# A change to a kernel

A Trainium2 kernel in raw Bass. Each change is traced through the code before it is run; then its result is given, and at the end why.

## The inputs

From the reference program:

~~~python
kernel_name = 'mk_dlrm_tower_d1_rec_r8_c8d6f2'
~~~

The reference program's inputs, by name, type and shape:

~~~text
r_gnn_feature: float32 [1024, 128]
ids: int32 [1024, 33]
tbl_0: float32 [1250, 128]
tbl_1: float32 [1000, 128]
tbl_2: float32 [125000, 128]
tbl_3: float32 [1250, 128]
tbl_4: float32 [1000, 128]
tbl_5: float32 [1250, 128]
tbl_6: float32 [1000, 128]
tbl_7: float32 [1000, 128]
tbl_8: float32 [12500, 128]
tbl_9: float32 [1000, 128]
tbl_10: float32 [1250, 128]
tbl_11: float32 [1000, 128]
tbl_12: float32 [1250, 128]
tbl_13: float32 [1250, 128]
tbl_14: float32 [1250, 128]
tbl_15: float32 [1000, 128]
tbl_16: float32 [1250, 128]
tbl_17: float32 [1250, 128]
tbl_18: float32 [12500, 128]
tbl_19: float32 [1000, 128]
tbl_20: float32 [1250, 128]
tbl_21: float32 [1000, 128]
tbl_22: float32 [1000, 128]
tbl_23: float32 [12500, 128]
tbl_24: float32 [1250, 128]
tbl_25: float32 [1250, 128]
tbl_26: float32 [12500, 128]
tbl_27: float32 [12500, 128]
tbl_28: float32 [1000, 128]
tbl_29: float32 [1000, 128]
tbl_30: float32 [1000, 128]
tbl_31: float32 [12500, 128]
tbl_32: float32 [12500, 128]
W_top1: float32 [384, 512]
b_top1: float32 [512]
W_top2: float32 [512, 256]
b_top2: float32 [256]
W_top3: float32 [256, 1]
L0_rec_attn_W: float32 [128, 128]
L0_rec_attn_b: float32 [128]
~~~

## The kernel

This version passes the check below. Lines that stand in the diff are not repeated here, as marked.

~~~python
import concourse.bass as bass
from concourse import mybir
from contextlib import ExitStack
BATCH, FIELDS, DIM, GNN = 1024, 33, 128, 128
VOCAB = [1250, 1000, 125000, 1250, 1000, 1250, 1000, 1000, 12500, 1000, 1250, 1000, 1250, 1250, 1250, 1000, 1250,
         1250, 12500, 1000, 1250, 1000, 1000, 12500, 1250, 1250, 12500, 12500, 1000, 1000, 1000, 12500, 12500]
HIDDEN1, HIDDEN2 = 512, 256
def dlrm_tower_kernel(nc, gnn_t, ids, tables, w_top1, b_top1, w_top2, b_top2, w_top3, attn_w_t, attn_b, out):
    fp32, fp32r, int32, uint32 = mybir.dt.float32, mybir.dt.float32r, mybir.dt.int32, mybir.dt.uint32
    ALU, ACT, AX = mybir.AluOpType, mybir.ActivationFunctionType, mybir.AxisListType
    P = 128
    TILES = BATCH // P
    SHIFTS = (FIELDS - 1) // 2
    PAIRS = SHIFTS * FIELDS
    HALF = PAIRS // 2
    WRAPPED = FIELDS + SHIFTS
    GROUPS, QUADS = 4, P // 4
    ITERS = QUADS // 2
    ROWS = 2 * GROUPS
    UNITS = ROWS // 2
    FINAL = 16
    FSTEPS = P // FINAL
    CHUNK = FINAL // 2
# ... lines 24 to 34 stand in the diff
        def sb(name, shape, dt=fp32):
            return ctx.enter_context(nc.sbuf_tensor(name, shape, dt))
        def sem(name):
# ... lines 38 to 46 stand in the diff
        zeros = sb("zeros", [P, GROUPS])
        weights = sb("weights", [P, FIELDS * (WRAPPED + 1)])
        weight_parts = sb("weight_parts", [P, FIELDS, PARTS], fp32r)
        weights_t = sb("weights_t", [P, EVEN, P], fp32r)
        field_parts = sb("field_parts", [P, 2, CHUNK, DIM], fp32r)
        weighted = sb("weighted", [P, FINAL, FIELDS])
# ... lines 53 to 58 stand in the diff
        w3 = sb("w3", [P, HIDDEN2 // P])
        b1 = sb("b1", [P, HIDDEN1 // P])
        b2 = sb("b2", [P, HIDDEN2 // P])
        neg_max = sb("neg_max", [P, 2])
# ... lines 63 to 69 stand in the diff
        index_loaded = sem("index_loaded")
        consts_loaded = sem("consts_loaded")
        tower_loaded = sem("tower_loaded")
        gathered = sem("gathered")
# ... lines 74 to 90 stand in the diff
        softmax_step = sem("softmax_step")
        parts_ready = sem("parts_ready")
        weights_filled = sem("weights_filled")
        weights_copied = sem("weights_copied")
        final_filled = sem("final_filled")
        final_multiplied = sem("final_multiplied")
        final_summed = sem("final_summed")
        ONE = 1
        fields_filled = sem("fields_filled")
        fields_copied = sem("fields_copied")
# ... lines 101 to 111 stand in the diff
        def wait_apart(eng, *waits):
            for semaphore, value in waits:
                eng.wait_ge(semaphore, value)
            eng.sem_inc(waits_passed, 1)
        block = ctx.enter_context(nc.Block())
        @block.sync
        def _(sp):
# ... lines 119 to 125 stand in the diff
                        for part, source in enumerate((raw_scratch, low_scratch, raw_scratch)):
                            src = source[bass.ds(P * T + FINAL * k + CHUNK * c, CHUNK), :, :]
                            dst = field_parts[part * FIELDS:(part + 1) * FIELDS, c, :, :].bitcast(fp32)
                            sp.dma_start(dst, src.rearrange("b j d -> j b d")).then_inc(parts_loaded[c], 16)
# ... lines 130 to 137 stand in the diff
                if has_prev:
                    load_parts(T - 1)
                if has_next:
                    store_rows(T + 1)
            load_index(0)
            sp.dma_start(attn_w[:, :], attn_w_t).then_inc(consts_loaded, 16)
            sp.dma_start(attn_bias[:, :], attn_b).then_inc(consts_loaded, 16)
            sp.dma_start(gnn[:, :], gnn_t).then_inc(consts_loaded, 16)
            sp.dma_start(w1[:, :, :], w_top1.rearrange("(k p) n -> p k n", p=P)).then_inc(tower_loaded, 16)
            sp.dma_start(w2[:, :, :], w_top2.rearrange("(k p) n -> p k n", p=P)).then_inc(tower_loaded, 16)
            sp.dma_start(w3[:, :], w_top3).then_inc(tower_loaded, 16)
            sp.dma_start(b1[:, :], b_top1).then_inc(tower_loaded, 16)
            sp.dma_start(b2[:, :], b_top2).then_inc(tower_loaded, 16)
            store_rows(0)
            tile(0, False, True)
# ... lines 153 to 160 stand in the diff
        def _(pool):
            def gather(T, f):
                if f == 0:
                    wait(pool, index_loaded, 16 * (T + 1))
                    if not (isinstance(T, int) and T == 0):
                        wait_apart(pool, (fields_filled, TGROUPS * T), (raw_stored, 16 * T),
                                   (low_made, LOW_PART_STEPS * T))
# ... lines 168 to 178 stand in the diff
                                      gnn[:, bass.ts(T, P)].rearrange("p (g t) -> p g t", g=GROUPS)
                                      [:, :, bass.ds(t, 1)].rearrange("p g o -> p (g o)")).then_inc(gnn_col_ready, 1)
# ... lines 181 to 193 stand in the diff
            nc.gpsimd.memset(zeros[:, :], 0.0)
            nc.gpsimd.memset(gnn_col[:, :, :, :], 0.0).then_inc(ident_zeroed, 1)
            pool.wait_ge(ident_zeroed, 2)
            nc.gpsimd.affine_select(out=ident[:, :], in_=ident[:, :], compare_op=ALU.not_equal, fill=1.0, base=0,
                                    pattern=[[-1, P]], channel_multiplier=1).then_inc(ident_made, 1)
            pool.wait_ge(consts_loaded, 48)
            tile(0, True)
            with pool.Fori(1, TILES - 1) as T:
                tile(T, True)
            tile(TILES - 1, False)
        @block.vector
        def _(dve):
            def wrap_fields(T):
                dve.wait_ge(fields_copied, TGROUPS * (T + 1))
                f = fields[:, bass.ds(T % 2, 1), :, :].rearrange("p o b f -> p (o b) f")
# ... lines 209 to 257 stand in the diff
                f = fields[:, bass.ds(T % 2, 1), bass.ds(FINAL * k, FINAL), 0:FIELDS].rearrange(
# ... lines 259 to 265 stand in the diff
                                        ALU.add).then_inc(final_summed, 1)
            def tile(T, has_prev, has_next):
# ... lines 268 to 311 stand in the diff
                act.wait_ge(neg_max_ready, T + 1)
                at = weights[:, :].rearrange("p (i w) -> p w i", w=WRAPPED + 1)[:, 1:1 + SHIFTS, :]
                nc.scalar.activation(at.rearrange("p (c k) i -> p c k i", c=2),
                                     scores_psum[:, :, 0:HALF].rearrange("p c (k i) -> p c k i", i=FIELDS),
                                     ACT.Exp, bias=neg_max[:, 1:2], accum_out=total[:, 0:1]).then_inc(exp_done, 1)
            def copy_weights(T, m):
                n = min(4, FIELDS - 4 * m)
                act.wait_ge(weights_filled, TGROUPS * T + m + 1)
                nc.scalar.activation(weights_t[0:PARTS, 4 * m:4 * m + n, :],
                                     side_psum[0:PARTS, m % 2, 0:n * P].rearrange("p (i b) -> p i b", b=P),
                                     ACT.Copy).then_inc(weights_copied, 1)
            def copy_fields(T, m):
                n = min(4, FIELDS - 4 * m)
                act.wait_ge(fields_filled, TGROUPS * T + m + 1)
# ... lines 326 to 417 stand in the diff
                    if not (isinstance(T, int) and T <= 1):
                        pe.wait_ge(final_multiplied, FSTEPS * (T - 1) + ONE)
                    else:
                        wait(pe, fields_copied, TGROUPS * T)
                elif m >= 2:
                    pe.wait_ge(fields_copied, TGROUPS * T + m - 1)
                for f in range(4 * m, min(4 * m + 4, FIELDS)):
                    last = nc.tensor.transpose(side_psum[:, m % 2, (f - 4 * m) * P:(f - 4 * m + 1) * P],
                                               rows[:, f, :], ident[:, :])
                last.then_inc(fields_filled, 1)
            def final(T, k):
                step = FSTEPS * T + k
                pe.wait_ge(weights_copied, TGROUPS * (T + 1))
                pe.wait_ge(final_multiplied, step + ONE)
                for c in range(2):
                    pe.wait_ge(parts_loaded[c], 48 * (step + 1))
                    for b in range(CHUNK):
                        at = weights_t[0:PARTS, :, bass.ds(FINAL * k + CHUNK * c + b, 1)].rearrange("p i o -> p (i o)")
# ... lines 436 to 512 stand in the diff
    from concourse.bass_utils import run_bass_kernel_spmd
    nc = bacc.Bacc("TRN2", target_bir_lowering=False, num_devices=1)
    arrays = {}
    def dram(name, array):
        array = np.ascontiguousarray(array)
        arrays[name] = array
        return nc.dram_tensor(name, array.shape, mybir.dt.from_np(array.dtype), kind="ExternalInput").ap()
    def columns(vector):
        return np.asarray(vector).reshape(-1, 128).T
    out = nc.dram_tensor("out", (BATCH, 1), mybir.dt.float32, kind="ExternalOutput").ap()
    dlrm_tower_kernel(
        nc,
        gnn_t=dram("gnn_t", np.asarray(inputs["r_gnn_feature"]).T),
        ids=dram("ids", inputs["ids"]),
        tables=[dram(f"tbl_{f}", inputs[f"tbl_{f}"]) for f in range(FIELDS)],
        w_top1=dram("w_top1", inputs["W_top1"]),
        b_top1=dram("b_top1", columns(inputs["b_top1"])),
        w_top2=dram("w_top2", inputs["W_top2"]),
        b_top2=dram("b_top2", columns(inputs["b_top2"])),
        w_top3=dram("w_top3", columns(inputs["W_top3"])),
        attn_w_t=dram("attn_w_t", np.asarray(inputs["L0_rec_attn_W"]).T),
        attn_b=dram("attn_b", np.asarray(inputs["L0_rec_attn_b"]).reshape(-1, 1)),
        out=out)
    got = run_bass_kernel_spmd(nc, [arrays], core_ids=[0])
    return got.results[0]["out"]
~~~

## The check

Each version is built for the chip and then run in the instruction-level simulator with its race detector on. The run must end, and the outputs must be finite and agree with the reference within bounds. A version can fail by a data race, a semaphore race, a deadlock, NaN or inf, wrong values, a read of memory that it has not written, or a refusal by the build. The simulator fills memory that was never written with NaN and refuses most reads of bytes that still belong to an earlier tile.

## Change 1, to the kernel above

~~~diff
--- before.py
+++ after.py
@@ -24,11 +24,13 @@
     EVEN = FIELDS + 1
     PARTS = 3 * FIELDS
     TGROUPS = (FIELDS + 3) // 4
-    LOW_PART_STEPS = 4
-    LOW_D = DIM // LOW_PART_STEPS
+    SPLIT = UNITS - 1
+    LOW_PART_STEPS = 3
+    LOW_FIELDS = FIELDS // LOW_PART_STEPS
+    STEP_SLOTS = 8
     U_WEIGHTS, U_FINAL, U_NEXT = 2, 3, 3 + FSTEPS
     GATHERS = FIELDS // U_NEXT
-    assert GATHERS * U_NEXT == FIELDS and U_NEXT + 1 + LOW_PART_STEPS == ITERS
+    assert GATHERS * U_NEXT == FIELDS and U_NEXT + 2 + LOW_PART_STEPS == ITERS
     low_scratch = nc.dram_tensor("low_scratch", (BATCH, FIELDS, DIM), fp32).ap()
     raw_scratch = nc.dram_tensor("raw_scratch", (BATCH, FIELDS, DIM), fp32).ap()
     with ExitStack() as ctx:
@@ -38,9 +40,11 @@
             return ctx.enter_context(nc.semaphore(name))
         index = sb("index", [P, FIELDS], int32)
         rows = sb("rows", [P, FIELDS, DIM])
-        low = sb("low", [P, FIELDS, DIM])
+        low = sb("low", [P, 2, LOW_FIELDS, DIM])
         fields = sb("fields", [P, 2, P, WRAPPED])
         inner = sb("inner", [P, UNITS, 2, PAIRS])
+        inner_high = sb("inner_high", [P, SPLIT, 2, PAIRS], fp32r)
+        inner_low = sb("inner_low", [P, SPLIT, 2, PAIRS], fp32r)
         fm = sb("fm", [P, 2, GROUPS, PAIRS])
         gnn = sb("gnn", [P, BATCH])
         gnn_col = sb("gnn_col", [P, 2, GROUPS, QUADS])
@@ -53,6 +57,8 @@
         attn_out = sb("attn_out", [P, BATCH])
         ident = sb("ident", [P, P])
         attn_w = sb("attn_w", [P, GNN])
+        attn_w_high = sb("attn_w_high", [P, GNN], fp32r)
+        attn_w_low = sb("attn_w_low", [P, GNN], fp32r)
         attn_bias = sb("attn_bias", [P, 1])
         w1 = sb("w1", [P, 3, HIDDEN1])
         w2 = sb("w2", [P, HIDDEN1 // P, HIDDEN2])
@@ -63,7 +69,7 @@
         total = sb("total", [P, 2])
         result = sb("result", [1, BATCH])
         h1 = fields[:, :, :, :].rearrange("p a b f -> p (a b f)")[:, 0:4 * BATCH].rearrange("p (m b) -> p m b", m=4)
-        h2 = low[:, :, :].rearrange("p f d -> p (f d)")[:, 0:2 * BATCH].rearrange("p (m b) -> p m b", m=2)
+        h2 = rows[:, :, :].rearrange("p f d -> p (f d)")[:, 0:2 * BATCH].rearrange("p (m b) -> p m b", m=2)
         main_psum = ctx.enter_context(nc.psum_tensor("main_psum", [P, 2, 2, 512], fp32))
         scores_psum = ctx.enter_context(nc.psum_tensor("scores_psum", [P, 2, 512], fp32))
         side_psum = ctx.enter_context(nc.psum_tensor("side_psum", [P, 2, 512], fp32))
@@ -74,17 +80,21 @@
         raw_stored = sem("raw_stored")
         low_stored = sem("low_stored")
         parts_loaded = [sem(f"parts_loaded{c}") for c in range(2)]
+        last_parts_loaded = [sem(f"last_parts_loaded{c}") for c in range(STEP_SLOTS)]
         stored = sem("stored")
         ident_zeroed = sem("ident_zeroed")
         ident_made = sem("ident_made")
         buffers_cleared = sem("buffers_cleared")
-        products_ready = sem("products_ready")
+        full_ready = sem("full_ready")
+        staged = sem("staged")
+        high_made = sem("high_made")
+        split_ready = sem("split_ready")
+        attn_w_split = sem("attn_w_split")
         main_done = sem("main_done")
         relu_done = sem("relu_done")
         gnn_col_cleared = sem("gnn_col_cleared")
         gnn_col_ready = sem("gnn_col_ready")
-        quad_scored = sem("quad_scored")
-        scores_ready = sem("scores_ready")
+        scored = sem("scored")
         max_ready = sem("max_ready")
         neg_max_ready = sem("neg_max_ready")
         exp_done = sem("exp_done")
@@ -101,11 +111,20 @@
         fields_wrapped = sem("fields_wrapped")
         low_masked = sem("low_masked")
         low_made = sem("low_made")
-        scaled = sem("scaled")
+        w1_summed = sem("w1_summed")
         layer_filled = sem("layer_filled")
         layer_copied = sem("layer_copied")
         waits_passed = sem("waits_passed")
         SOFTMAX_STEPS = 4
+        TOWER_COLUMNS = [slice(0, BATCH // 2), slice(BATCH // 2, BATCH - P), slice(BATCH - P, BATCH)]
+        TOWER_BANKS = (HIDDEN1 + HIDDEN2) // P + 1
+        step_banks = (side_psum, scores_psum)
+        def last_slot(slot):
+            if slot < 2:
+                return field_parts[:, slot, :, :]
+            buffer, at = ((inner_high, slot - 2) if slot < 5 else (inner_low, slot - 5))
+            flat = buffer[:, :, :, :].rearrange("p u r q -> p (u r q)")
+            return flat[:, CHUNK * DIM * at:CHUNK * DIM * (at + 1)].rearrange("p (b d) -> p b d", d=DIM)
         def wait(eng, semaphore, value):
             if not isinstance(value, int) or value > 0:
                 eng.wait_ge(semaphore, value)
@@ -119,7 +138,7 @@
             def load_index(T):
                 sp.dma_start(index[:, :], ids[bass.ts(T, P), :]).then_inc(index_loaded, 16)
             def load_parts(T):
-                wait_apart(sp, (raw_stored, 16 * (T + 1)), (low_stored, 16 * (T + 1)))
+                wait_apart(sp, (raw_stored, 16 * (T + 1)), (low_stored, 16 * LOW_PART_STEPS * (T + 1)))
                 with sp.Fori(0, FSTEPS) as k:
                     sp.wait_ge(final_filled, FSTEPS * T + k + ONE)
                     for c in range(2):
@@ -130,8 +149,11 @@
             def store_rows(T):
                 sp.wait_ge(gathered, 16 * FIELDS * (T + 1))
                 sp.dma_start(raw_scratch[bass.ts(T, P), :, :], rows[:, :, :]).then_inc(raw_stored, 16)
-                sp.wait_ge(low_made, LOW_PART_STEPS * (T + 1))
-                sp.dma_start(low_scratch[bass.ts(T, P), :, :], low[:, :, :]).then_inc(low_stored, 16)
+                for third in range(LOW_PART_STEPS):
+                    n = LOW_PART_STEPS * T + third
+                    sp.wait_ge(low_made, n + 1)
+                    dst = low_scratch[bass.ts(T, P), LOW_FIELDS * third:LOW_FIELDS * (third + 1), :]
+                    sp.dma_start(dst, low[:, third % 2, :, :]).then_inc(low_stored, 16)
             def tile(T, has_prev, has_next):
                 if has_next:
                     load_index(T + 1)
@@ -153,8 +175,20 @@
             with sp.Fori(1, TILES - 1) as T:
                 tile(T, True, True)
             tile(TILES - 1, True, False)
-            load_parts(TILES - 1)
-            sp.wait_ge(layer_copied, 2 * 7)
+            T = TILES - 1
+            sp.wait_ge(raw_stored, 16 * TILES)
+            sp.wait_ge(low_stored, 16 * LOW_PART_STEPS * TILES)
+            sp.wait_ge(main_done, BATCH)
+            sp.wait_ge(final_filled, FSTEPS * T + ONE)
+            for chunk in range(2 * FSTEPS):
+                slot = chunk % STEP_SLOTS
+                if chunk >= STEP_SLOTS:
+                    sp.wait_ge(final_filled, FSTEPS * T + (chunk - STEP_SLOTS) // 2 + 1 + ONE)
+                for part, source in enumerate((raw_scratch, low_scratch, raw_scratch)):
+                    src = source[P * T + CHUNK * chunk:P * T + CHUNK * (chunk + 1), :, :]
+                    dst = last_slot(slot)[part * FIELDS:(part + 1) * FIELDS, :, :].bitcast(fp32)
+                    sp.dma_start(dst, src.rearrange("b j d -> j b d")).then_inc(last_parts_loaded[slot], 16)
+            sp.wait_ge(layer_copied, TOWER_BANKS * len(TOWER_COLUMNS))
             sp.dma_start(out.rearrange("b o -> o b"), result[:, :]).then_inc(stored, 16)
             sp.wait_ge(stored, 16)
         @block.gpsimd
@@ -168,11 +202,11 @@
                 nc.gpsimd.indirect_dma_start(
                     out=rows[:, f, :], out_offset=None, in_=tables[f],
                     in_offset=bass.IndirectOffsetOnAxis(ap=index[:, f:f + 1], axis=0)).then_inc(gathered, 16)
-            def set_column(T, t, s, first):
-                q = QUADS * T + t
+            def set_column(T, u, s, first=False):
+                t = 2 * u + s
                 before = QUADS - 2 + s if first else t - 2
-                if not isinstance(q, int) or q > 1:
-                    wait_apart(pool, (quad_scored, q - 1))
+                if not first or s == 0 and not (isinstance(T, int) and T == 0):
+                    wait_apart(pool, (scored, ITERS * T + (0 if first else u)))
                 nc.gpsimd.tensor_copy(gnn_col[:, s, :, bass.ds(before, 1)].rearrange("p g o -> p (g o)"),
                                       zeros[:, :]).then_inc(gnn_col_cleared, 1)
                 nc.gpsimd.tensor_copy(gnn_col[:, s, :, bass.ds(t, 1)].rearrange("p g o -> p (g o)"),
@@ -181,13 +215,13 @@
             def tile(T, has_next):
                 for u in range(U_NEXT):
                     for s in range(2):
-                        set_column(T, 2 * u + s, s, u == 0)
+                        set_column(T, u, s, u == 0)
                     if has_next:
                         for f in range(GATHERS * u, GATHERS * (u + 1)):
                             gather(T + 1, f)
                 with pool.Fori(U_NEXT, ITERS) as u:
                     for s in range(2):
-                        set_column(T, 2 * u + s, s, False)
+                        set_column(T, u, s)
             for f in range(FIELDS):
                 gather(0, f)
             nc.gpsimd.memset(ident[:, :], 0.0).then_inc(ident_zeroed, 1)
@@ -209,49 +243,77 @@
                 nc.vector.tensor_copy(f[:, :, FIELDS:WRAPPED], f[:, :, 0:SHIFTS]).then_inc(fields_wrapped, 1)
                 dve.wait_ge(fields_wrapped, T + 1)
             def product(T, u, n):
-                w = UNITS * ITERS * T + UNITS * u + n
                 t = 2 * u + n // 2
-                wait(dve, main_done, 2 * (w - UNITS + 1))
+                it = ITERS * T + u
+                if not (isinstance(it, int) and it == 0):
+                    if n == 0:
+                        dve.wait_ge(main_done, ROWS * (it - 1) + 2)
+                    else:
+                        dve.wait_ge(split_ready, SPLIT * (it - 1) + n)
                 start = (T % 2) * (P * WRAPPED) + (GROUPS // 2 * (n % 2) * QUADS + t) * WRAPPED
                 row = 2 * P * WRAPPED
                 left = bass.AP(fields, start, [[row, P], [QUADS * WRAPPED, 2], [0, SHIFTS], [1, FIELDS]])
                 right = bass.AP(fields, start + 1, [[row, P], [QUADS * WRAPPED, 2], [1, SHIFTS], [1, FIELDS]])
                 nc.vector.tensor_tensor(inner[:, n, :, :].rearrange("p r (k i) -> p r k i", k=SHIFTS), left, right,
-                                        ALU.mult).then_inc(products_ready, 1)
-            def iteration(T, u, step=None):
-                for n in range(UNITS):
-                    product(T, u, n)
-                    if n == 1 and step is not None:
-                        final(T - 1, step)
-            def make_low(T, quarter):
-                d = bass.ds(LOW_D * quarter, LOW_D)
-                n = LOW_PART_STEPS * T + quarter
-                nc.vector.tensor_scalar(low[:, :, d].bitcast(uint32), rows[:, :, d].bitcast(uint32), 0xFFFFF000,
-                                        None, ALU.bitwise_and).then_inc(low_masked, 1)
+                                        ALU.mult).then_inc(staged if n else full_ready, 1)
+            def remainder(T, u, n):
+                it = ITERS * T + u
+                dve.wait_ge(high_made, SPLIT * it + n)
+                nc.vector.tensor_tensor(inner_low[:, n - 1, :, :], inner[:, n, :, :],
+                                        inner_high[:, n - 1, :, :].bitcast(fp32), ALU.subtract).then_inc(split_ready, 1)
+            def iteration(T, u, between=()):
+                between = list(between) + [None] * 3
+                product(T, u, 0)
+                product(T, u, 1)
+                if between[0]:
+                    between[0]()
+                product(T, u, 2)
+                remainder(T, u, 1)
+                if between[1]:
+                    between[1]()
+                product(T, u, 3)
+                remainder(T, u, 2)
+                if between[2]:
+                    between[2]()
+                remainder(T, u, 3)
+            def make_low(T, third):
+                n = LOW_PART_STEPS * T + third
+                part = rows[:, LOW_FIELDS * third:LOW_FIELDS * (third + 1), :]
+                to = low[:, third % 2, :, :]
+                if third == 0:
+                    if not (isinstance(T, int) and T == 0):
+                        dve.wait_ge(low_stored, 16 * LOW_PART_STEPS * T)
+                elif third == 2:
+                    dve.wait_ge(low_stored, 16 * (n - 1))
+                nc.vector.tensor_scalar(to.bitcast(uint32), part.bitcast(uint32), 0xFFFFF000, None,
+                                        ALU.bitwise_and).then_inc(low_masked, 1)
                 dve.wait_ge(low_masked, n + 1)
-                nc.vector.tensor_tensor(low[:, :, d], rows[:, :, d], low[:, :, d], ALU.subtract).then_inc(low_made, 1)
-            def softmax(T):
-                square = weights[:, 0:FIELDS * WRAPPED].rearrange("p (i j) -> p i j", j=WRAPPED)
-                dve.wait_ge(scores_ready, T + 1)
+                nc.vector.tensor_tensor(to, part, to, ALU.subtract).then_inc(low_made, 1)
+            square = weights[:, 0:FIELDS * WRAPPED].rearrange("p (i j) -> p i j", j=WRAPPED)
+            def softmax_max(T):
+                dve.wait_ge(scored, ITERS * (T + 1))
                 nc.vector.tensor_reduce(neg_max[:, 0:1], scores_psum[:, :, 0:HALF], AX.XY, ALU.max).then_inc(max_ready, 1)
                 dve.wait_ge(max_ready, T + 1)
                 nc.vector.tensor_scalar(neg_max[:, 1:2], neg_max[:, 0:1], -1.0, None, ALU.mult).then_inc(neg_max_ready, 1)
+            def softmax_norm(T):
                 dve.wait_ge(exp_done, T + 1)
                 nc.vector.reciprocal(total[:, 1:2], total[:, 0:1]).then_inc(softmax_step, 1)
                 dve.wait_ge(softmax_step, SOFTMAX_STEPS * T + 1)
                 nc.vector.tensor_scalar(weights[:, 0:FIELDS * WRAPPED], weights[:, 0:FIELDS * WRAPPED], total[:, 1:2],
-                                        None, ALU.mult).then_inc(softmax_step, 1)
+                                        100.0, ALU.mult, ALU.mult).then_inc(softmax_step, 1)
                 dve.wait_ge(softmax_step, SOFTMAX_STEPS * T + 2)
                 nc.vector.tensor_copy(square[:, SHIFTS + 1:FIELDS, 0:SHIFTS],
                                       square[:, SHIFTS + 1:FIELDS, FIELDS:WRAPPED]).then_inc(softmax_step, 1)
+            def softmax_high(T):
                 dve.wait_ge(softmax_step, SOFTMAX_STEPS * T + 3)
                 nc.vector.tensor_copy(
                     weight_parts[:, :, 0:2 * FIELDS].rearrange("p i (c j) -> p i c j", c=2),
                     square[:, :, None, 0:FIELDS].to_broadcast([P, FIELDS, 2, FIELDS])).then_inc(softmax_step, 1)
+            def softmax_low(T):
                 dve.wait_ge(softmax_step, SOFTMAX_STEPS * T + 4)
                 nc.vector.tensor_tensor(weight_parts[:, :, 2 * FIELDS:PARTS], square[:, :, 0:FIELDS],
                                         weight_parts[:, :, 0:FIELDS].bitcast(fp32), ALU.subtract).then_inc(parts_ready, 1)
-            def final(T, k):
+            def final(T, k, banks=side_psum):
                 step = FSTEPS * T + k
                 dve.wait_ge(final_filled, step + 1 + ONE)
                 dve.wait_ge(final_summed, step + ONE)
@@ -259,7 +321,7 @@
                     "p o (c b) f -> p (o c) b f", c=2)
                 nc.vector.tensor_tensor(
                     weighted[:, :, :].rearrange("p (c b) f -> p c b f", c=2),
-                    side_psum[:, :, 0:CHUNK * EVEN].rearrange("p c (b f) -> p c b f", f=EVEN)[:, :, :, 0:FIELDS],
+                    banks[:, :, 0:CHUNK * EVEN].rearrange("p c (b f) -> p c b f", f=EVEN)[:, :, :, 0:FIELDS],
                     f, ALU.mult).then_inc(final_multiplied, 1)
                 dve.wait_ge(final_multiplied, step + 1 + ONE)
                 nc.vector.tensor_reduce(attn_out[:, bass.ds(P * T + FINAL * k, FINAL)], weighted[:, :, :], AX.X,
@@ -268,44 +330,54 @@
                 wrap_fields(T)
                 iteration(T, 0)
                 if has_prev:
-                    softmax(T - 1)
-                with dve.Fori(1, U_FINAL + 1) as u:
+                    softmax_max(T - 1)
+                    iteration(T, 1, (lambda: softmax_norm(T - 1), lambda: softmax_high(T - 1),
+                                     lambda: softmax_low(T - 1)))
+                else:
+                    iteration(T, 1)
+                with dve.Fori(2, U_FINAL + 1) as u:
                     iteration(T, u)
                 with dve.Fori(U_FINAL + 1, U_NEXT + 1) as u:
-                    iteration(T, u, u - (U_FINAL + 1) if has_prev else None)
+                    iteration(T, u, (lambda: final(T - 1, u - (U_FINAL + 1)),) if has_prev else ())
                 if has_prev:
                     wait_apart(dve, (weights_filled, TGROUPS * T))
                 if has_next:
-                    wait_apart(dve, (gathered, 16 * FIELDS * (T + 2)),
-                               (low_stored, 16 * (T + 1)))
-                with dve.Fori(U_NEXT + 1, ITERS) as u:
-                    iteration(T, u)
-                    if has_next:
-                        make_low(T + 1, u - (U_NEXT + 1))
+                    wait_apart(dve, (gathered, 16 * FIELDS * (T + 2)))
+                iteration(T, U_NEXT + 1)
+                for third in range(LOW_PART_STEPS):
+                    iteration(T, U_NEXT + 2 + third, (lambda: make_low(T + 1, third),) if has_next else ())
             dve.sem_inc(final_multiplied, ONE)
             dve.sem_inc(final_summed, ONE)
             nc.vector.memset(weights[:, :], 0.0)
             nc.vector.memset(weights_t[:, :, :].bitcast(fp32), 0.0).then_inc(buffers_cleared, 1)
+            dve.wait_ge(consts_loaded, 48)
+            nc.vector.tensor_copy(attn_w_high[:, :], attn_w[:, :]).then_inc(attn_w_split, 1)
+            dve.wait_ge(attn_w_split, 1)
+            nc.vector.tensor_tensor(attn_w_low[:, :], attn_w[:, :], attn_w_high[:, :].bitcast(fp32),
+                                    ALU.subtract).then_inc(attn_w_split, 1)
+            dve.wait_ge(tower_loaded, 80)
+            nc.vector.tensor_tensor(w1[:, 0, :], w1[:, 0, :], w1[:, 2, :], ALU.add).then_inc(w1_summed, 1)
             dve.wait_ge(gathered, 16 * FIELDS)
-            for quarter in range(LOW_PART_STEPS):
-                make_low(0, quarter)
+            for third in range(LOW_PART_STEPS):
+                make_low(0, third)
             tile(0, False, True)
             with dve.Fori(1, TILES - 1) as T:
                 tile(T, True, True)
             tile(TILES - 1, True, False)
-            softmax(TILES - 1)
-            with dve.Fori(0, FSTEPS) as k:
-                final(TILES - 1, k)
-            dve.wait_ge(final_summed, FSTEPS * TILES + ONE)
-            nc.vector.tensor_scalar(attn_out[:, :], attn_out[:, :], 100.0, None, ALU.mult).then_inc(scaled, 1)
+            softmax_max(TILES - 1)
+            softmax_norm(TILES - 1)
+            softmax_high(TILES - 1)
+            softmax_low(TILES - 1)
+            for k in range(FSTEPS):
+                final(TILES - 1, k, step_banks[k % 2])
         @block.scalar
         def _(act):
             def relu(T, u, b):
                 n = P * T + ROWS * u + b
                 s, g = b // GROUPS, b % GROUPS
                 act.wait_ge(main_done, n + 1)
-                if g == 0:
-                    wait(act, quad_scored, QUADS * T + 2 * u + s - 1)
+                if b == 0:
+                    wait(act, scored, ITERS * T + u)
                 nc.scalar.activation(fm[:, s, g, :].rearrange("p (c h) -> p c h", c=2), main_psum[:, b % 2, :, 0:HALF],
                                      ACT.Relu, bias=attn_bias[:, 0:1]).then_inc(relu_done, 1)
             def exponentials(T):
@@ -326,92 +398,117 @@
                 f = fields[:, bass.ds(T % 2, 1), :, 4 * m:4 * m + n].rearrange("p o b f -> p f (o b)")
                 nc.scalar.activation(f, side_psum[:, m % 2, 0:n * P].rearrange("p (f b) -> p f b", b=P),
                                      ACT.Copy).then_inc(fields_copied, 1)
-            def iteration(T, u, also=None, tile_of=None):
+            def high(T, u, n):
+                it = ITERS * T + u
+                act.wait_ge(staged, SPLIT * it + n)
+                if not (isinstance(it, int) and it == 0):
+                    act.wait_ge(main_done, ROWS * (it - 1) + 2 * (n + 1))
+                nc.scalar.activation(inner_high[:, n - 1, :, :], inner[:, n, :, :], ACT.Copy).then_inc(high_made, 1)
+            def iteration(T, u, also=None, last=False):
                 for b in range(ROWS):
+                    n = b // 2 + 3
+                    if b % 2 == 0 and n % UNITS != 0:
+                        if n < UNITS:
+                            high(T, u, n)
+                        elif not last:
+                            high(T, u + 1, n - UNITS)
                     relu(T, u, b)
                     if also:
-                        also(tile_of, b)
+                        also(b)
                 if also:
-                    also(tile_of, ROWS)
+                    also(ROWS)
             def tile(T, has_prev, has_next):
-                for b in range(ROWS):
-                    relu(T, 0, b)
-                    if b == GROUPS and has_prev:
+                def after_scores(b):
+                    if b == 2:
                         exponentials(T - 1)
+                iteration(T, 0, after_scores if has_prev else None)
                 iteration(T, 1)
-                iteration(T, U_WEIGHTS, copy_weights if has_prev else None, T - 1)
+                iteration(T, U_WEIGHTS, (lambda m: copy_weights(T - 1, m)) if has_prev else None)
                 with act.Fori(U_FINAL, U_NEXT) as u:
                     iteration(T, u)
                 if has_prev:
                     act.wait_ge(final_multiplied, FSTEPS * T + ONE)
-                if has_next:
-                    iteration(T, U_NEXT, copy_fields, T + 1)
-                else:
-                    iteration(T, U_NEXT)
-                with act.Fori(U_NEXT + 1, ITERS) as u:
+                iteration(T, U_NEXT, (lambda m: copy_fields(T + 1, m)) if has_next else None)
+                with act.Fori(U_NEXT + 1, ITERS - 1) as u:
                     iteration(T, u)
+                iteration(T, ITERS - 1, last=not has_next)
+            def tower(part, bank):
+                cols = TOWER_COLUMNS[part]
+                width = cols.stop - cols.start
+                jobs = [(h1[:, m, cols], b1[:, m:m + 1]) for m in range(HIDDEN1 // P)]
+                jobs += [(h2[:, m, cols], b2[:, m:m + 1]) for m in range(HIDDEN2 // P)]
+                for to, bias in jobs:
+                    act.wait_ge(layer_filled, bank + 1)
+                    nc.scalar.activation(to, main_psum[:, bank % 2, 0, 0:width], ACT.Relu,
+                                         bias=bias).then_inc(layer_copied, 1)
+                    bank += 1
+                act.wait_ge(layer_filled, bank + 1)
+                nc.scalar.activation(result[0:1, cols], main_psum[0:1, bank % 2, 0, 0:width],
+                                     ACT.Copy).then_inc(layer_copied, 1)
+                return bank + 1
             for m in range(TGROUPS):
                 copy_fields(0, m)
             act.wait_ge(consts_loaded, 48)
             act.wait_ge(buffers_cleared, 1)
+            high(0, 0, 1)
+            high(0, 0, 2)
             tile(0, False, True)
             with act.Fori(1, TILES - 1) as T:
                 tile(T, True, True)
             tile(TILES - 1, True, False)
             exponentials(TILES - 1)
+            act.wait_ge(tower_loaded, 80)
+            bank = tower(0, 0)
             for m in range(TGROUPS):
                 copy_weights(TILES - 1, m)
-            act.wait_ge(tower_loaded, 80)
-            n = 0
-            for half in range(2):
-                cols = slice(512 * half, 512 * half + 512)
-                for m in range(HIDDEN1 // P):
-                    act.wait_ge(layer_filled, n + 1)
-                    nc.scalar.activation(h1[:, m, cols], main_psum[:, n % 2, 0, :], ACT.Relu,
-                                         bias=b1[:, m:m + 1]).then_inc(layer_copied, 1)
-                    n += 1
-                for m in range(HIDDEN2 // P):
-                    act.wait_ge(layer_filled, n + 1)
-                    nc.scalar.activation(h2[:, m, cols], main_psum[:, n % 2, 0, :], ACT.Relu,
-                                         bias=b2[:, m:m + 1]).then_inc(layer_copied, 1)
-                    n += 1
-                act.wait_ge(layer_filled, n + 1)
-                nc.scalar.activation(result[0:1, cols], main_psum[0:1, n % 2, 0, :], ACT.Copy).then_inc(layer_copied, 1)
-                n += 1
+            bank = tower(1, bank)
+            tower(2, bank)
         @block.tensor
         def _(pe):
             def main(T, u, b):
                 n = P * T + ROWS * u + b
-                if b % 2 == 0:
-                    pe.wait_ge(products_ready, UNITS * ITERS * T + UNITS * u + b // 2 + 1)
+                unit, row = b // 2, b % 2
+                if row == 0:
+                    it = ITERS * T + u
+                    if unit == 0:
+                        pe.wait_ge(full_ready, it + 1)
+                    else:
+                        pe.wait_ge(split_ready, SPLIT * it + unit)
                 wait(pe, relu_done, n - 1)
                 for c in range(2):
-                    last = nc.tensor.matmul(main_psum[:, b % 2, c, 0:HALF], attn_w[:, :],
-                                            inner[:, b // 2, b % 2, c * HALF:(c + 1) * HALF], start=True, stop=True)
+                    half = slice(c * HALF, (c + 1) * HALF)
+                    if unit == 0:
+                        passes = [(attn_w, inner[:, 0, row, half])]
+                    else:
+                        high, low_ = inner_high[:, unit - 1, row, half], inner_low[:, unit - 1, row, half]
+                        passes = [(attn_w_high, high), (attn_w_low, high), (attn_w_high, low_)]
+                    for i, (w, x) in enumerate(passes):
+                        last = nc.tensor.matmul(main_psum[:, b % 2, c, 0:HALF], w[:, :], x, start=i == 0,
+                                                stop=i == len(passes) - 1)
                 last.then_inc(main_done, 1)
-            def score(T, t, s, start=False, stop=False):
-                q = QUADS * T + t
-                pe.wait_ge(relu_done, GROUPS * (q + 1))
-                pe.wait_ge(gnn_col_ready, q + 1)
+            def score(T, u, start=False, stop=False):
+                it = ITERS * T + u
+                pe.wait_ge(relu_done, ROWS * (it + 1))
+                pe.wait_ge(gnn_col_ready, 2 * (it + 1))
                 if start:
                     wait(pe, exp_done, T)
-                for c in range(2):
-                    for g in range(GROUPS):
-                        last = nc.tensor.matmul(scores_psum[QUADS * g:QUADS * (g + 1), c, 0:HALF], gnn_col[:, s, g, :],
-                                                fm[:, s, g, c * HALF:(c + 1) * HALF], start=start, stop=stop)
-                last.then_inc(quad_scored, 1)
+                for s in range(2):
+                    for c in range(2):
+                        for g in range(GROUPS):
+                            last = nc.tensor.matmul(
+                                scores_psum[QUADS * g:QUADS * (g + 1), c, 0:HALF], gnn_col[:, s, g, :],
+                                fm[:, s, g, c * HALF:(c + 1) * HALF], start=start and s == 0, stop=stop and s == 1)
+                last.then_inc(scored, 1)
             def transpose_weights(T, m):
                 if m == 0:
                     pe.wait_ge(parts_ready, T + 1)
-                    pe.wait_ge(fields_copied, TGROUPS * min_tile(T + 2))
+                    pe.wait_ge(fields_copied, TGROUPS * (TILES if isinstance(T, int) else T + 2))
                 elif m >= 2:
                     pe.wait_ge(weights_copied, TGROUPS * T + m - 1)
                 for i in range(4 * m, min(4 * m + 4, FIELDS)):
                     last = nc.tensor.transpose(side_psum[0:PARTS, m % 2, (i - 4 * m) * P:(i - 4 * m + 1) * P],
                                                weight_parts[:, i, :].bitcast(fp32), ident[:, :])
                 last.then_inc(weights_filled, 1)
-            def min_tile(T):
-                return min(T, TILES) if isinstance(T, int) else T
             def transpose_fields(T, m):
                 if m == 0:
                     pe.wait_ge(gathered, 16 * FIELDS * (T + 1))
@@ -436,77 +533,86 @@
                         last = nc.tensor.matmul(side_psum[:, c, EVEN * b:EVEN * (b + 1)],
                                                 field_parts[0:PARTS, c, b, :], at, start=True, stop=True)
                 last.then_inc(final_filled, 1)
-            def iteration(T, u, also=None, tile_of=None, step=None):
+            def last_final(k):
+                step = FSTEPS * (TILES - 1) + k
+                pe.wait_ge(final_multiplied, step - 1 + ONE)
+                for c in range(2):
+                    chunk = 2 * k + c
+                    pe.wait_ge(last_parts_loaded[chunk % STEP_SLOTS], 48 * (chunk // STEP_SLOTS + 1))
+                    for b in range(CHUNK):
+                        last = nc.tensor.matmul(step_banks[k % 2][:, c, EVEN * b:EVEN * (b + 1)],
+                                                last_slot(chunk % STEP_SLOTS)[0:PARTS, b, :],
+                                                weights_t[0:PARTS, :, CHUNK * chunk + b], start=True, stop=True)
+                last.then_inc(final_filled, 1)
+            def iteration(T, u, also=None, step=None):
                 for b in range(ROWS):
                     main(T, u, b)
-                    if b % GROUPS == 1:
-                        s = b // GROUPS
-                        score(T, 2 * u + s - 1, 1 - s)
+                    if b == 0:
+                        score(T, u - 1, start=isinstance(u, int) and u == 1)
                     if also:
-                        also(tile_of, b)
+                        also(b)
                     if b == GROUPS and step is not None:
                         final(T - 1, step)
                 if also:
-                    also(tile_of, ROWS)
+                    also(ROWS)
             def tile(T, has_prev, has_next):
                 for b in range(ROWS):
                     main(T, 0, b)
-                    if b == 1 and has_prev:
-                        last_quad(T - 1)
-                    if b == GROUPS + 1:
-                        score(T, 0, 0, start=True)
+                    if b == 0 and has_prev:
+                        score(T - 1, ITERS - 1, stop=True)
                 iteration(T, 1)
-                iteration(T, U_WEIGHTS, transpose_weights if has_prev else None, T - 1)
+                iteration(T, U_WEIGHTS, (lambda m: transpose_weights(T - 1, m)) if has_prev else None)
                 with pe.Fori(U_FINAL, U_NEXT) as u:
                     iteration(T, u, step=u - U_FINAL if has_prev else None)
-                iteration(T, U_NEXT, transpose_fields if has_next else None, T + 1)
+                iteration(T, U_NEXT, (lambda m: transpose_fields(T + 1, m)) if has_next else None)
                 with pe.Fori(U_NEXT + 1, ITERS) as u:
                     iteration(T, u)
-            def last_quad(T):
-                score(T, QUADS - 1, 1, stop=True)
-                pe.wait_ge(quad_scored, QUADS * (T + 1))
-                nc.tensor.nop().then_inc(scores_ready, 1)
             pe.sem_inc(final_filled, ONE)
             pe.wait_ge(ident_made, 1)
             for m in range(TGROUPS):
                 transpose_fields(0, m)
             pe.wait_ge(consts_loaded, 48)
+            pe.wait_ge(attn_w_split, 2)
             tile(0, False, True)
             with pe.Fori(1, TILES - 1) as T:
                 tile(T, True, True)
             tile(TILES - 1, True, False)
-            last_quad(TILES - 1)
+            score(TILES - 1, ITERS - 1, stop=True)
+            def tower(part, bank):
+                cols = TOWER_COLUMNS[part]
+                width = cols.stop - cols.start
+                layers = [[(w1[:, 0, m * P:(m + 1) * P], gnn[:, cols]), (w1[:, 1, m * P:(m + 1) * P], attn_out[:, cols])]
+                          for m in range(HIDDEN1 // P)]
+                layers += [[(w2[:, k, m * P:(m + 1) * P], h1[:, k, cols]) for k in range(HIDDEN1 // P)]
+                           for m in range(HIDDEN2 // P)]
+                layers += [[(w3[:, k:k + 1], h2[:, k, cols]) for k in range(HIDDEN2 // P)]]
+                for job, terms in enumerate(layers):
+                    if job in (HIDDEN1 // P, HIDDEN1 // P + HIDDEN2 // P):
+                        pe.wait_ge(layer_copied, bank)
+                    else:
+                        wait(pe, layer_copied, bank - 1)
+                    outputs = 1 if job == len(layers) - 1 else P
+                    for i, (w, x) in enumerate(terms):
+                        last = nc.tensor.matmul(main_psum[0:outputs, bank % 2, 0, 0:width], w, x, start=i == 0,
+                                                stop=i == len(terms) - 1)
+                    last.then_inc(layer_filled, 1)
+                    bank += 1
+                return bank
+            pe.wait_ge(tower_loaded, 80)
+            pe.wait_ge(w1_summed, 1)
+            pe.wait_ge(relu_done, BATCH)
+            pe.wait_ge(final_summed, FSTEPS * (TILES - 1) + ONE)
+            bank = tower(0, 0)
             for m in range(TGROUPS):
                 transpose_weights(TILES - 1, m)
-            with pe.Fori(0, FSTEPS) as k:
-                final(TILES - 1, k)
-            pe.wait_ge(tower_loaded, 80)
-            pe.wait_ge(scaled, 1)
-            n = 0
-            features = (gnn, attn_out, gnn)
-            for half in range(2):
-                cols = slice(512 * half, 512 * half + 512)
-                for m in range(HIDDEN1 // P):
-                    wait(pe, layer_copied, n - 1)
-                    for k, feature in enumerate(features):
-                        last = nc.tensor.matmul(main_psum[:, n % 2, 0, :], w1[:, k, m * P:(m + 1) * P],
-                                                feature[:, cols], start=k == 0, stop=k == 2)
-                    last.then_inc(layer_filled, 1)
-                    n += 1
-                pe.wait_ge(layer_copied, n)
-                for m in range(HIDDEN2 // P):
-                    wait(pe, layer_copied, n - 1)
-                    for k in range(HIDDEN1 // P):
-                        last = nc.tensor.matmul(main_psum[:, n % 2, 0, :], w2[:, k, m * P:(m + 1) * P],
-                                                h1[:, k, cols], start=k == 0, stop=k == HIDDEN1 // P - 1)
-                    last.then_inc(layer_filled, 1)
-                    n += 1
-                pe.wait_ge(layer_copied, n)
-                for k in range(HIDDEN2 // P):
-                    last = nc.tensor.matmul(main_psum[0:1, n % 2, 0, :], w3[:, k:k + 1], h2[:, k, cols],
-                                            start=k == 0, stop=k == HIDDEN2 // P - 1)
-                last.then_inc(layer_filled, 1)
-                n += 1
+            pe.wait_ge(weights_copied, TGROUPS * TILES)
+            for k in range(FSTEPS // 2):
+                last_final(k)
+            bank = tower(1, bank)
+            for k in range(FSTEPS // 2, FSTEPS):
+                last_final(k)
+            pe.wait_ge(final_summed, FSTEPS * TILES + ONE)
+            tower(2, bank)
 def kernel(**inputs):
     import numpy as np
     import concourse.bacc as bacc
~~~

### Trace

1. Hunks in order.
 - Constants: SPLIT=3, LOW_PART_STEPS=3, LOW_FIELDS=11, STEP_SLOTS=8.
 - Buffers: `low` becomes two slots of 11 fields; fp32r `inner_high`, `inner_low`, `attn_w_high`, `attn_w_low` are new; `h2` moves from `low` to `rows`.
 - Semaphores: `full_ready`, `staged`, `high_made`, `split_ready`, `attn_w_split`, `scored`, `w1_summed`, eight `last_parts_loaded`.
 - Sync: low rows stored in thirds; the last tile's parts go through `last_slot`.
 - Pool: `set_column` waits `scored`.
 - Vector: product/remainder, split softmax, `make_low` by thirds, scale 100 folded into the weights.
 - Scalar: `high`, tower in three column parts.
 - Tensor: three fp32r passes, one `score` per iteration, `last_final` alternating `side_psum` and `scores_psum`.

2. Constants. U_NEXT = 11 and 11+2+3 = 16 = ITERS. GATHERS = 3. Both asserts hold.

3. Space in bytes per partition. index 132, rows 16896, low 11264, fields 50176, inner 16896, the two inner halves 25344, fm 16896: 137604. gnn 4096, gnn_col 1024, zeros 16, weights 6600, weight_parts 13068, weights_t 17408, field_parts 8192, weighted 2112: 190120. attn_out 4096, ident 512, three attn_w 1536, bias 4, w1 6144, w2 4096, small ones 48, result 4096: 210652. The usable space is about 208 KiB, about 212,800. It fits by about 2,100, and rounding of some thirty tensors to 32 bytes stays below that.

4. Does the product pipeline order its buffers? For it=1, n=0, Vector waits `main_done` 2, the two reads of `inner[:,0]`. For n=2 it waits `split_ready` 2, so remainder(0,2) is finished, and that waited `high_made` 2, so Scalar's read is over too. `inner_high[1]` is rewritten after `main_done` 0+6, which covers rows 4 and 5. `inner_low[1]` is rewritten after `high_made` 5, which carries the same wait. The numbers shift by 3 and 8 per iteration up to it=127.

5. Can Scalar and Vector block each other? At b=0 `n=3` gives high(u,3); b=2 gives none; b=4 and b=6 give high(u+1,1) and high(u+1,2). Before b=4 Vector needs `main_done` 8u+2, then split_ready 3u+1, both reached. High(u+1,1) needs 8u+4, and main b=3 needs only relus 0 and 1. High(u+1,2) needs product 2, which stands after `between[0]`, possibly final(T-1,k). That waits on Tensor's final at b=4 of iteration u, which needs relus up to 2 only. No cycle. With `last=True` the final highs are skipped, as are the products.

6. Score. `relu` b=0 waits `scored` 16T+u; score(u-1) brings that value and comes after main b=0. start holds for s=0 alone, each (c,g) being its own bank and quadrant, so s=1 accumulates. score(T,0,start) waits `exp_done` T. Pool waits 16T+u before altering a column pair. Both column increments are counted by `2 * (it + 1)`.

7. Softmax in the new places: softmax_max waits scored 16T, exponentials come after relu b=2 of iteration 0, and softmax_norm is in iteration 1 between products. exp_done is reachable, since Scalar requires only neg_max_ready before it. The factor 100 is applied once.

8. `make_low` and the thirds. Writer: Vector into `low[:, third % 2]`. Reader: Sync's three stores, each `.then_inc(low_stored, 16)`. For T=0: third 0 fills slot 0, third 1 fills slot 1, third 2 wants slot 0 again after `dve.wait_ge(low_stored, 16 * (n - 1))` with n=2, hence 16. Sync issues store 0 at `low_made` 1 and store 1 at `low_made` 2, with no `low_stored` wait between. When Vector stands at 16, `low_made` is already 2 or about to be, so both stores may be in flight on one semaphore.

9. Which increments can meet that 16? The Trainium skill's DMA page says that each DMA's increments come from up to 16 engines that finish independently, that completion is not FIFO per issuing engine, and that two DMAs in flight on one semaphore let a wait pass early through the later DMA's increments. So a mix from store 0 and store 1 can make 16 while store 0 still reads slot 0. Each later tile repeats it: T=1 waits 64 with stores 4 and 5 open. Other split waits here use a semaphore per piece: `parts_loaded[c]`, `last_parts_loaded[slot]`. The third 0 wait, 48T, has no later store in flight, so it is sound. This suspicion stays open: no line closes it.

10. `h2` in `rows`. Last reader by DMA: the raw store of tile 7, `raw_stored` 128. Scalar writes h2 in tower(0). Tensor's gates are `relu_done` 1024 and `final_summed` 57. final(6) rests on load_parts(6), which waits raw_stored 112, not 128. Only Sync waits 128, ahead of the last loads, and tower(0) does not depend on them. Nothing but the queue's issue order puts that store before the write; by the same skill rule that is no completion order. A second possible fault, much later.

11. Last tile slots. 3072 of 3168 elements are used in each inner half. Sync waits `main_done` 1024 and final_filled 57, covering mains and final(6). Chunk 8 waits 58, the first last_final, before refilling slot 0. Slots 48 and 96 are separate. last_final k waits multiplied 56+k, so the bank two steps back is free; `scores_psum` is free after exp. weights_copied 72 precedes it.

12. Tower. h1 lies in `fields` buffer 0 (4096 of 6272), tile 6, whose finals are done at 57; tile 7 is in buffer 1. Columns 0–511 and 512–895 are tiles 0–6; the last part waits 65. Count 7·3 = 21 agrees with Sync. w1[:,0]+w1[:,2] is awaited through `w1_summed`.

13. Weighing. Space, pipeline cycles and values close. The `low_stored` wait in make_low(0, 2) is met first of all and can be satisfied by increments of two unordered DMAs; the `rows` overlap would be a data race at the end. Either is harmless only if one queue's DMAs are held to complete in order. The forecast is a semaphore race on `low_stored`.

Verdict before the run: it fails with a semaphore race (chance of passing: 27 in 100).

### Result

The version failed with a semaphore race.

~~~text
SemaphoreRace: DVE (I-1189) waits for semaphore $105 low_stored >= 16, which can be met by SP (I-64) (incremented it to 16) and also by SP (I-66) (incremented it to 32): on hardware the wait may pass after either.
~~~

## Trying a fix

Step 9 found it: in `make_low(0, 2)` the wait for `low_stored` 16 can be met by increments of I-64, store 0, or I-66, store 1. Each slot of `low` needs its own count. Step 10's unguarded `h2` overlap also needs a wait for `raw_stored` 128.

~~~diff
--- before.py
+++ after.py
@@ -79,5 +79,5 @@
         gathered = sem("gathered")
         raw_stored = sem("raw_stored")
-        low_stored = sem("low_stored")
+        low_stored = [sem(f"low_stored{c}") for c in range(2)]
         parts_loaded = [sem(f"parts_loaded{c}") for c in range(2)]
         last_parts_loaded = [sem(f"last_parts_loaded{c}") for c in range(STEP_SLOTS)]
@@ -139,5 +139,5 @@
                 sp.dma_start(index[:, :], ids[bass.ts(T, P), :]).then_inc(index_loaded, 16)
             def load_parts(T):
-                wait_apart(sp, (raw_stored, 16 * (T + 1)), (low_stored, 16 * LOW_PART_STEPS * (T + 1)))
+                wait_apart(sp, (raw_stored, 16 * (T + 1)), (low_stored[0], 32 * (T + 1)), (low_stored[1], 16 * (T + 1)))
                 with sp.Fori(0, FSTEPS) as k:
                     sp.wait_ge(final_filled, FSTEPS * T + k + ONE)
@@ -154,5 +154,5 @@
                     sp.wait_ge(low_made, n + 1)
                     dst = low_scratch[bass.ts(T, P), LOW_FIELDS * third:LOW_FIELDS * (third + 1), :]
-                    sp.dma_start(dst, low[:, third % 2, :, :]).then_inc(low_stored, 16)
+                    sp.dma_start(dst, low[:, third % 2, :, :]).then_inc(low_stored[third % 2], 16)
             def tile(T, has_prev, has_next):
                 if has_next:
@@ -178,5 +178,6 @@
             T = TILES - 1
             sp.wait_ge(raw_stored, 16 * TILES)
-            sp.wait_ge(low_stored, 16 * LOW_PART_STEPS * TILES)
+            sp.wait_ge(low_stored[0], 32 * TILES)
+            sp.wait_ge(low_stored[1], 16 * TILES)
             sp.wait_ge(main_done, BATCH)
             sp.wait_ge(final_filled, FSTEPS * T + ONE)
@@ -281,9 +282,8 @@
                 part = rows[:, LOW_FIELDS * third:LOW_FIELDS * (third + 1), :]
                 to = low[:, third % 2, :, :]
-                if third == 0:
-                    if not (isinstance(T, int) and T == 0):
-                        dve.wait_ge(low_stored, 16 * LOW_PART_STEPS * T)
-                elif third == 2:
-                    dve.wait_ge(low_stored, 16 * (n - 1))
+                if third == 2:
+                    dve.wait_ge(low_stored[0], 32 * T + 16)
+                elif not (isinstance(T, int) and T == 0):
+                    dve.wait_ge(low_stored[third], 16 * (2 - third) * T)
                 nc.vector.tensor_scalar(to.bitcast(uint32), part.bitcast(uint32), 0xFFFFF000, None,
                                         ALU.bitwise_and).then_inc(low_masked, 1)
@@ -459,4 +459,5 @@
             exponentials(TILES - 1)
             act.wait_ge(tower_loaded, 80)
+            act.wait_ge(raw_stored, 16 * TILES)
             bank = tower(0, 0)
             for m in range(TGROUPS):
~~~

Slot 0 counts 32 per tile and slot 1 counts 16. Each store on a slot is issued only after Vector waited for that slot's earlier store, so no wait can be met by a mixture. The Sync totals match. Scalar's wait for 128 closes the `rows` overlap and depends only on stores already issued. One more semaphore and an extra register expression are small risks; a different hidden fault is the larger one. Chance of passing: 77 in 100.

The patched version passed the check.

The run confirms that one semaphore per slot of `low` cures the race; the patched version was not run on a chip. Store 1 may still be in flight while Vector reuses slot 0. "Step 10's unguarded `h2` overlap also needs a wait" is false: with the slot counts exact, Vector's wait in `make_low(7, 2)` already covers that read. Scalar's `raw_stored` wait is therefore more order than needed.

## Why change 1 failed

The Trainium skill's DMA page gives the rule: a store's 16 is made of increments from engines that finish independently, so two stores in flight on one semaphore can fill a count together. Before the change one store per tile carried `low_stored`, and the next one needed `low_made` from after Vector's wait.

A chip can be harmed (not run): if some engines finished both stores and others neither, Vector would overwrite slot 0 bytes not yet read, and `low_scratch` would hold wrong remainders.

The trace in hindsight. The forecast before the first run was right. Steps 8 and 9 decided it, with the right wait, value and pair of stores.

Step 10 misses a link in "Nothing but the queue's issue order puts that store before the write": `make_low(7, 2)` waits for tile 7's third 0 store, issued after the raw store on the same queue. Both span 128 partitions, so 16 engines, and within one ring a later packet's write comes after an earlier packet's read. Tensor's wait for `final_summed` 57 carries that order on to Scalar's write. In the failing version Vector's wait was itself mixable, so the `rows` overlap was a consequence of the `low_stored` fault and not a separate one; the patched version makes the wait exact. Step 13 repeats the omission in "Either is harmless only if": the overlap is harmless once that wait is exact, with no order of completion on the queue.

Step 11's "Slots 48 and 96" is false: there are eight slots; 48 and 96 are wait values.

Step 9's "stores 4 and 5 open" miscounts: numbered from store 0, as the step does, the two stores that can meet T=1's wait for 64 are 3 and 4.

To carry over. When one store is split into several that share a semaphore, check each intermediate wait for a later store whose increments are ordered neither after the wait nor after the increments that the wait counts; if there is one, the value does not identify the buffer that is free.
